# A change to a kernel

A Trainium2 kernel in raw Bass. Each change is traced through the code before it is run; then its result is given, and at the end why.

## The inputs

From the reference program:

~~~python
kernel_name = 'mk_adj_seq_d1_adj_r2_2232e3'
_drawn_inputs = setup_inputs
def setup_inputs(seed: int=0):
    np.random.seed(seed)
    _w = jnp.asarray
    def _rec_inputs():
        import jax
        import jax.numpy as jnp
        _gk = jax.random.key(seed)
        x = -0.0005207 + 1.001 * jax.random.normal(jax.random.fold_in(_gk, 1), (64, 128, 256), jnp.float32)
        _a = jax.random.bernoulli(jax.random.fold_in(_gk, 2), 0.0625, (64, 128, 128))
        _a = jnp.logical_or(_a, jnp.swapaxes(_a, -1, -2))
        _a = jnp.logical_or(_a, jnp.eye(128, dtype=bool))
        adj = _a.astype(jnp.int32)
        return (x, adj)
    x, adj = _rec_inputs()
    def _L0_gnn_setup():
        import jax, jax.numpy as jnp
        import numpy as np
        B, S, D, H = (2, 1024, 256, 8)
        HD = D // H
        EPS = 1e-05
        def _ln(x, g, b):
            mu = jnp.mean(x, axis=-1, keepdims=True)
            var = jnp.mean((x - mu) ** 2, axis=-1, keepdims=True)
            return (x - mu) * jax.lax.rsqrt(var + EPS) * g + b
        key = jax.random.key(seed)
        ks = jax.random.split(key, 16)
        x = jax.random.normal(ks[0], (B, S, D), dtype=jnp.float32)
        adj = jax.random.randint(ks[1], (B, S, S), 0, 2, dtype=jnp.int32)
        adj = adj.at[:, jnp.arange(S), jnp.arange(S)].set(1)
        edge_attr = jax.random.normal(ks[2], (B, S, S), dtype=jnp.float32)
        sc = 1.0 / np.sqrt(D)
        p = lambda k, shp: jax.random.normal(k, shp, dtype=jnp.float32) * sc
        return {'x': x, 'adj_matrix': adj, 'edge_attr_matrix': edge_attr, 'ln1_g': jnp.ones((D,)), 'ln1_b': jnp.zeros((D,)), 'ln2_g': jnp.ones((D,)), 'ln2_b': jnp.zeros((D,)), 'wq': p(ks[3], (D, D)), 'bq': jnp.zeros((D,)), 'wk': p(ks[4], (D, D)), 'bk': jnp.zeros((D,)), 'wv': p(ks[5], (D, D)), 'bv': jnp.zeros((D,)), 'wo': p(ks[6], (D, D)), 'bo': jnp.zeros((D,)), 'w1': p(ks[7], (D, 4 * D)), 'b1': jnp.zeros((4 * D,)), 'w2': p(ks[8], (4 * D, D)), 'b2': jnp.zeros((D,))}
    _L0_gnn_all = _L0_gnn_setup()
    _L0_gnn_in = {k: v for k, v in _L0_gnn_all.items() if k in ('ln1_g', 'ln1_b', 'ln2_g', 'ln2_b', 'wq', 'bq', 'wk', 'bk', 'wv', 'bv', 'wo', 'bo', 'w1', 'b1', 'w2', 'b2')}
    del _L0_gnn_all
    return {'x': x, 'adj': adj, 'L0_gnn_ln1_g': _L0_gnn_in['ln1_g'], 'L0_gnn_ln1_b': _L0_gnn_in['ln1_b'], 'L0_gnn_ln2_g': _L0_gnn_in['ln2_g'], 'L0_gnn_ln2_b': _L0_gnn_in['ln2_b'], 'L0_gnn_wq': _L0_gnn_in['wq'], 'L0_gnn_bq': _L0_gnn_in['bq'], 'L0_gnn_wk': _L0_gnn_in['wk'], 'L0_gnn_bk': _L0_gnn_in['bk'], 'L0_gnn_wv': _L0_gnn_in['wv'], 'L0_gnn_bv': _L0_gnn_in['bv'], 'L0_gnn_wo': _L0_gnn_in['wo'], 'L0_gnn_bo': _L0_gnn_in['bo'], 'L0_gnn_w1': _L0_gnn_in['w1'], 'L0_gnn_b1': _L0_gnn_in['b1'], 'L0_gnn_w2': _L0_gnn_in['w2'], 'L0_gnn_b2': _L0_gnn_in['b2']}
def setup_inputs(seed=0):
    import zlib
    import numpy as np
    out = dict(_drawn_inputs(seed))
    spreads = {'L0_gnn_ln1_g': (1.0, 0.2),
     'L0_gnn_ln1_b': (0.0, 0.1),
     'L0_gnn_ln2_g': (1.0, 0.2),
     'L0_gnn_ln2_b': (0.0, 0.1),
     'L0_gnn_bq': (0.0, 0.267),
     'L0_gnn_bk': (0.0, 0.8),
     'L0_gnn_bv': (0.0, 0.1),
     'L0_gnn_bo': (0.0, 0.1),
     'L0_gnn_b1': (0.0, 0.1),
     'L0_gnn_b2': (0.0, 0.1)}
    factors = {}
    for name, (base, spread) in spreads.items():
        noise = np.random.default_rng([zlib.crc32(name.encode()), seed]).standard_normal(out[name].shape)
        drawn = base * np.exp(spread * noise) if base else spread * noise
        out[name] = jnp.asarray(drawn.astype(out[name].dtype))
    for name, factor in factors.items():
        out[name] = (out[name] * factor).astype(out[name].dtype)
    return out
~~~

## The kernel

This version passes the check below. Parts that the changes do not touch are left out, as marked.

~~~python
from contextlib import ExitStack
import concourse.bass as bass
from concourse import mybir
ALU = mybir.AluOpType
ACT = mybir.ActivationFunctionType
F32 = mybir.dt.float32
F32R = mybir.dt.float32r
I32 = mybir.dt.int32
P = 128
D = 256
DC = D // P
NH = 8
HD = D // NH
HC = P // HD
FF = 4 * D
# ... lines 16 to 21 stand in the diff
UNIT = 8
def gnn_layer(nc, x, adj, ln1_g, ln1_b, ln2_g, ln2_b, wq, bq, wk, bk, wv, bv, wo, bo, w1, b1, w2, b2, out):
    NG = x.shape[0] // GG
    xs = x.rearrange("b s d -> (b s) d")
    adjs = adj.rearrange("b s t -> (b s) t")
    outs = out.rearrange("b s d -> (b s) d")
    ROWS = T // UNIT
    with ExitStack() as ctx:
        def sb(name, shape, dt=F32):
            return ctx.enter_context(nc.sbuf_tensor(name, shape, dt))
        def sem(name):
            return ctx.enter_context(nc.semaphore(name))
# ... lines 34 to 39 left out
        bias_col = sb("bias_col", [P, 3 * DC + FC])
        bq_scaled = sb("bq_scaled", [P, DC])
        bo_row = sb("bo_row", [P, D])
        b2_row = sb("b2_row", [P, D])
        ident = sb("ident", [P, P])
# ... lines 45 to 52 left out
        mv1 = sb("mv1", [P, GG, 2])
        ve1 = sb("ve1", [P, GG])
        rs1 = sb("rs1", [P, GG])
        nx = sb("nx", [P, GG, D])
        nxT_hi = sb("nxT_hi", [P, DC, T], F32R)
        nxT_lo = sb("nxT_lo", [P, DC, T], F32R)
        qT = sb("qT", [P, DC, T])
        kT = sb("kT", [P, DC, T])
        v = sb("v", [P, GG, D])
# ... lines 62 to 68 stand in the diff
        probT = sb("probT", [P, NH, P])
        rT = sb("rT", [P, DC, P])
        oT = sb("oT", [P, DC, P])
        oT_hi = sb("oT_hi", [P, DC, P], F32R)
        oT_lo = sb("oT_lo", [P, DC, P], F32R)
        x1 = sb("x1", [P, GG, D])
        st2 = sb("st2", [P, GG, 6])
        mv2 = sb("mv2", [P, GG, 2])
# ... lines 77 to 94 stand in the diff
        s_bcol, d_bcol, s_bo, d_bo = sem("s_bcol"), sem("d_bcol"), sem("s_bo"), sem("d_bo")
        d_st1, d_mv1, p_ve1, p_rs1, d_nx = sem("d_st1"), sem("d_mv1"), sem("p_ve1"), sem("p_rs1"), sem("d_nx")
        s_nxT, a_nxT, d_nxT = sem("s_nxT"), sem("a_nxT"), sem("d_nxT")
        s_qk, a_qk, s_v, d_v = sem("s_qk"), sem("a_qk"), sem("s_v"), sem("d_v")
        d_adj, d_bias, p_xbo = sem("d_adj"), sem("d_bias"), sem("p_xbo")
        s_score, d_score, a_prob = sem("s_score"), sem("d_score"), sem("a_prob")
        s_probT, a_probT, d_probT = sem("s_probT"), sem("a_probT"), sem("d_probT")
        d_rinv, d_rwide, s_rT, a_rT = sem("d_rinv"), sem("d_rwide"), sem("s_rT"), sem("a_rT")
        s_oT, d_oT, a_oThi, d_oTlo = sem("s_oT"), sem("d_oT"), sem("a_oThi"), sem("d_oTlo")
        s_proj, d_x1, d_st2, d_mv2 = sem("s_proj"), sem("d_x1"), sem("d_st2"), sem("d_mv2")
        p_ve2, p_rs2, d_n2, p_x1b2 = sem("p_ve2"), sem("p_rs2"), sem("d_n2"), sem("p_x1b2")
        s_n2T, a_n2T, d_n2T = sem("s_n2T"), sem("a_n2T"), sem("d_n2T")
        s_up, a_h, d_hhi, d_hlo, s_down, d_y = (sem("s_up"), sem("a_h"), sem("d_hhi"), sem("d_hlo"),
                                                sem("s_down"), sem("d_y"))
        PER = UNIT // GG
        HALF = UNIT // DC
        def wait(eng, semaphore, value):
            if not isinstance(value, int) or value > 0:
                eng.wait_ge(semaphore, value)
        def split_product(psum, w, n_from, n_to, a_hi, a_lo, k, first, last, skip=False):
            for t, (l, r) in enumerate(((lo[w], a_hi), (hi[w], a_lo), (hi[w], a_hi))):
                mm = nc.tensor.matmul(psum, l[:, k, n_from:n_to], r, start=first and t == 0, stop=last and t == 2)
            return mm
        def split_product_rows(psum, a_hi, a_lo, w, k, first, last, skip=False):
            for t, (l, r) in enumerate(((a_hi, lo[w]), (a_lo, hi[w]), (a_hi, hi[w]))):
                mm = nc.tensor.matmul(psum, l, r[:, k, :], start=first and t == 0, stop=last and t == 2,
# ... lines 121 to 133 stand in the diff
                sp.dma_start(x_in[:, :, :], xs[bass.ds(g * ROWS, T), :].rearrange("(j p) d -> p j d", p=P)).then_inc(dma_x, 16)
            def load_adj(g):
                sp.dma_start(adj_in[:, :, :], adjs[bass.ds(g * ROWS, T), :].rearrange("(j p) d -> p j d", p=P)).then_inc(dma_adj, 16)
            load_x(0)
            with nc.allow_non_contiguous_dma(reason="vectors onto partitions, once"):
                for n, vec in enumerate((ln1_g, ln1_b, ln2_g, ln2_b)):
                    sp.dma_start(ln_cols[:, n, :], vec.rearrange("(k p) -> p k", p=P)).then_inc(dma_small, 16)
                for n, vec in enumerate((bq, bk, bv, b1)):
                    k = vec.shape[0] // P
                    sp.dma_start(bias_in[:, DC * n:DC * n + k], vec.rearrange("(k p) -> p k", p=P)).then_inc(dma_small, 16)
            for dst, vec in ((bo_row, bo), (b2_row, b2)):
                sp.dma_start(dst[:, :], vec.rearrange("(a d) -> a d", a=1).to_broadcast([P, D])).then_inc(dma_small, 16)
            for n, w in (("wq", wq), ("wk", wk), ("wv", wv)):
                sp.dma_start(raw[n][:, :, :], w.rearrange("(k p) n -> p k n", p=P)).then_inc(dma_qkv, 16)
# ... lines 148 to 175 stand in the diff
        def _(pool):
            pool.memset(ident[:, :], 0.0).then_inc(p_const, 1)
            pool.memset(eps_t[:, :], EPS).then_inc(p_const, 1)
            pool.memset(mhalf[:, :], -0.5).then_inc(p_const, 1)
            pool.wait_ge(p_const, 3)
            pool.affine_select(out=ident[:, :], in_=ident[:, :], compare_op=ALU.not_equal, fill=1.0, base=0,
                               pattern=[[-1, P]], channel_multiplier=1).then_inc(p_ident, 1)
            def rstd(mv, ve, rs, js, d_mv, p_ve, p_rs, at, inc):
                j0, j1 = js
                pool.wait_ge(d_mv, at)
                pool.tensor_tensor(ve[:, j0:j1], mv[:, j0:j1, 1], eps_t[:, j0:j1], ALU.add).then_inc(p_ve, inc)
                pool.wait_ge(p_ve, at)
# ... lines 188 to 213 stand in the diff
            pe.wait_ge(dma_small, 160)
            pe.wait_ge(dma_qkv, 48)
            pe.wait_ge(dma_rest, 48)
            col = 0
            for n, ln_b, chunks in (("wq", 1, DC), ("wk", 1, DC), ("wv", 1, DC), ("w1", 3, FC)):
                for m in range(chunks):
                    for k in range(DC):
                        mm = nc.tensor.matmul(att[:, 0, col:col + 1], raw[n][:, k, m * P:(m + 1) * P],
                                              ln_cols[:, ln_b, k:k + 1], start=(k == 0), stop=(k == DC - 1))
                    col += 1
            mm.then_inc(s_bcol, 1)
            pe.wait_ge(d_bcol, 1)
            for k in range(DC):
                mm = nc.tensor.matmul(att[:, 1, 0:D], bias_col[:, 2 * DC + k:2 * DC + k + 1].to_broadcast([P, P]),
# ... lines 228 to 236 stand in the diff
                    mm = nc.tensor.transpose(step[:, k, j * P:(j + 1) * P], nx[:, j, k * P:(k + 1) * P], ident[:, :])
                mm.then_inc(s_nxT, HALF)
            def project_qk(ga, m):
                if m == 0:
# ... lines 241 to 285 stand in the diff
                    p0 = (hh % HC) * HD
                    mm = nc.tensor.matmul(att[p0:p0 + HD, 3, (hh // HC) * P:(hh // HC + 1) * P],
                                          v[:, j, hh * HD:(hh + 1) * HD], probT[:, hh, :], start=True, stop=True,
                                          tile_position=(0, p0))
                mm.then_inc(s_oT, PER)
            def project_out(g, j):
                pe.wait_ge(a_rT, g + PER * (j + 1))
                pe.wait_ge(d_oTlo, g + PER * (j + 1))
                for k in range(DC):
# ... lines 295 to 365 stand in the diff
            act.wait_ge(dma_small, 160)
            act.wait_ge(dma_qkv, 48)
            for n in ("wq", "wk", "wv"):
                for k in range(DC):
                    w = act.activation(hi[n][:, k, :], raw[n][:, k, :], ACT.Identity, scale=ln_cols[:, 0, k:k + 1])
# ... lines 371 to 373 left out
            for k in range(DC):
                w = act.activation(hi["w1"][:, k, :], raw["w1"][:, k, :], ACT.Identity, scale=ln_cols[:, 2, k:k + 1])
            w.then_inc(a_whi, 1)
            act.copy(hi["w2"][:, :, :], raw["w2"][:, :, :]).then_inc(a_whi, 1)
            def nxT_high(ga, k):
                act.wait_ge(s_nxT, ga + HALF * (k + 1))
# ... lines 380 to 390 stand in the diff
                act.copy(n2T_hi[:, k, :], step[:, k, :]).then_inc(a_n2T, HALF)
            def gelu(gc, c):
                act.wait_ge(s_up, gc + c + 1)
                if c >= 2:
                    act.wait_ge(d_hlo, gc + c - 1)
                act.activation(h[:, c % 2, :], step[:, c % 2, :], ACT.Gelu,
                               bias=bias_col[:, 3 * DC + c:3 * DC + c + 1]).then_inc(a_h, 1)
            def softmax(g, j):
# ... lines 399 to 410 stand in the diff
                act.wait_ge(d_oT, g + PER * (j + 1))
                act.copy(oT_hi[:, :, :], oT[:, :, :]).then_inc(a_oThi, PER)
            act.wait_ge(d_bcol, 2)
            for k in range(DC):
# ... lines 415 to 450 stand in the diff
            def low(out_, full, high):
                return dve.tensor_tensor(out_, full, high.bitcast(F32), ALU.subtract)
            def ln_stats(src, st, mv, js, d_st, d_mv, at, inc):
# ... lines 454 to 456 left out
                dve.wait_ge(d_st, at)
# ... lines 458 to 461 left out
            def ln1_stats(ga):
                dve.wait_ge(dma_x, 2 * ga + 16)
                ln_stats(x_in, st1, mv1, range(GG), d_st1, d_mv1, ga + UNIT, UNIT)
            def ln1_apply(ga):
                dve.wait_ge(p_rs1, ga + UNIT)
                for j in range(GG):
                    i = dve.tensor_scalar(nx[:, j, :], x_in[:, j, :], mv1[:, j, 0:1], rs1[:, j:j + 1],
                                          ALU.subtract, ALU.mult)
                i.then_inc(d_nx, UNIT)
# ... lines 471 to 479 stand in the diff
                dve.scalar_tensor_tensor(out=adj_e[:, :, :], in0=adj_in[:, :, :], scalar=0.1, in1=adj_in[:, :, :],
                                         op0=ALU.mult, op1=ALU.mult).then_inc(d_adj, HALF)
                dve.wait_ge(d_adj, ga + UNIT)
                dve.scalar_tensor_tensor(out=edge_bias[:, :, :], in0=adj_m[:, :, :], scalar=MASKED, in1=adj_e[:, :, :],
                                         op0=ALU.mult, op1=ALU.add).then_inc(d_bias, UNIT)
            def score_max(g, j):
# ... lines 486 to 495 left out
            def sums_inverse(g, j):
                dve.wait_ge(a_prob, g + PER * (j + 1))
                dve.reciprocal(rinv[:, :], lsum[:, :]).then_inc(d_rinv, PER)
                dve.wait_ge(d_rinv, g + PER * (j + 1))
                dve.tensor_copy(r_wide[:, :].rearrange("p (h d) -> p h d", h=NH),
                                rinv[:, :].unsqueeze(2).to_broadcast([P, NH, HD])).then_inc(d_rwide, PER)
            def probT_out(g, j):
                dve.wait_ge(s_probT, g + PER * (j + 1))
                dve.tensor_copy(probT[:, 4:8, :], att[:, 1, :].rearrange("p (h q) -> p h q", h=4)).then_inc(d_probT, PER)
            def normalise(g, j):
                dve.wait_ge(s_oT, g + PER * (j + 1))
                dve.wait_ge(a_rT, g + PER * (j + 1))
                dve.tensor_tensor(oT[:, :, :], att[:, 3, 0:D].rearrange("p (c q) -> p c q", c=DC), rT[:, :, :],
                                  ALU.mult).then_inc(d_oT, PER)
                dve.wait_ge(a_oThi, g + PER * (j + 1))
                low(oT_lo[:, :, :], oT[:, :, :], oT_hi[:, :, :]).then_inc(d_oTlo, PER)
            def residual(g, j):
                dve.wait_ge(p_xbo, g + PER * (j + 1))
                wait(dve, p_x1b2, g - UNIT + PER * (j + 1))
                dve.wait_ge(s_proj, g + PER * (j + 1))
                dve.tensor_tensor(x1[:, j, :], att[:, 2, D:2 * D], x_bo[:, j, :], ALU.add).then_inc(d_x1, PER)
                dve.wait_ge(d_x1, g + PER * (j + 1))
                ln_stats(x1, st2, mv2, (j,), d_st2, d_mv2, g + PER * (j + 1), PER)
            def ln2_apply(g, j):
                dve.wait_ge(p_rs2, g + PER * (j + 1))
                dve.tensor_scalar(n2[:, j, :], x1[:, j, :], mv2[:, j, 0:1], rs2[:, j:j + 1], ALU.subtract,
                                  ALU.mult).then_inc(d_n2, PER)
            def n2T_low(gc, k):
                dve.wait_ge(a_n2T, gc + HALF * (k + 1))
# ... lines 525 to 543 stand in the diff
                dve.wait_ge(a_whi, m + 1)
                for k in range(DC):
# ... lines 546 to 548 left out
            ln1_apply(0)
            dve.wait_ge(s_bcol, 1)
            dve.tensor_tensor(bias_col[:, :], att[:, 0, 0:3 * DC + FC], bias_in[:, :], ALU.add).then_inc(d_bcol, 1)
            dve.wait_ge(d_bcol, 1)
            dve.tensor_scalar(bq_scaled[:, :], bias_col[:, 0:DC], SCALE, None, ALU.mult).then_inc(d_bcol, 1)
            dve.wait_ge(s_bo, 1)
            dve.tensor_tensor(bo_row[:, :], att[:, 1, 0:D], bo_row[:, :], ALU.add).then_inc(d_bo, 1)
            for k in range(DC):
                nxT_low(0, k)
# ... lines 558 to 615 stand in the diff
_OUTS = [((64, 128, 256), 'float32')]
def kernel(**inputs):
# ... lines 618 to 634 left out
~~~

## The check

Each version is built for the chip and then run in the instruction-level simulator with its race detector on. The run must end, and the outputs must be finite and agree with the reference within bounds. A version can fail by a data race, a semaphore race, a deadlock, NaN or inf, wrong values, a read of memory that it has not written, or a refusal by the build. The simulator fills memory that was never written with NaN and refuses most reads of bytes that still belong to an earlier tile. The race detector takes semaphore waits and drains, with what follows from them, as order. Queue order serves between TensorE's matmuls and transposes, except in the row-tile case below; on another engine it does not order a compute instruction's write after an earlier compute instruction's read, whatever the distance. It also counts as data races, when nothing orders them, two engines on one PSUM bank and 32-partition quadrant, reads included; two matmuls from different row tiles of one tiling mode into one bank and quadrant; and two Pool instructions in which different Q7 cores both read or both write the same 16 partitions, the cores being counted from each operand's start partition. A wait on an engine's compute instruction covers its earlier compute instructions. Most reads of SBUF or PSUM bytes last written under another tensor's name are refused, padding included.

## Change 1, to the kernel above

~~~diff
--- before.py
+++ after.py
@@ -16,6 +16,7 @@
 FC = FF // P
 GG = 4
 T = GG * P
+HB = 4
 EPS = 1e-5
 SCALE = float(HD) ** -0.5
 MASKED = 1e30
@@ -62,7 +63,7 @@
         x_bo = sb("x_bo", [P, GG, D])
         sneg = sb("sneg", [P, NH, P])
         mneg = sb("mneg", [P, NH])
-        prob = sb("prob", [P, NH, P])
+        prob = sb("prob", [P, 2, NH, P])
         lsum = sb("lsum", [P, NH])
         rinv = sb("rinv", [P, NH])
         r_wide = sb("r_wide", [P, D])
@@ -77,18 +78,18 @@
         ve2 = sb("ve2", [P, GG])
         rs2 = sb("rs2", [P, GG])
         n2 = sb("n2", [P, GG, D])
-        x1_b2 = sb("x1_b2", [P, GG, D])
+        x1_b2 = sb("x1_b2", [P, 2 * GG * D])
         n2T_hi = sb("n2T_hi", [P, DC, T], F32R)
         n2T_lo = sb("n2T_lo", [P, DC, T], F32R)
         h = sb("h", [P, 2, T])
-        h_hi = sb("h_hi", [P, 2, T], F32R)
-        h_lo = sb("h_lo", [P, 2, T], F32R)
+        h_hi = sb("h_hi", [P, HB, T], F32R)
+        h_lo = sb("h_lo", [P, HB, T], F32R)
         y = sb("y", [P, GG, D])
         att = ctx.enter_context(nc.psum_tensor("att", [P, 4, 512], F32))
         step = ctx.enter_context(nc.psum_tensor("step", [P, 2, 512], F32))
         mlp = ctx.enter_context(nc.psum_tensor("mlp", [P, 2, 512], F32))
         dma_small, dma_qkv, dma_rest = sem("dma_small"), sem("dma_qkv"), sem("dma_rest")
-        d_alone, sp_alone = sem("d_alone"), sem("sp_alone")
+        d_alone, sp_alone, p_alone = sem("d_alone"), sem("sp_alone"), sem("p_alone")
         dma_x, dma_adj, dma_out = sem("dma_x"), sem("dma_adj"), sem("dma_out")
         p_ident, p_const = sem("p_ident"), sem("p_const")
         a_whi, d_wlo = sem("a_whi"), sem("d_wlo")
@@ -121,13 +122,14 @@
                                       skip_group_check=skip)
             return mm
         block = ctx.enter_context(nc.Block())
+        FIRST, LAST = 3, NG - 2
         def pipeline(eng, body):
-            body(0, a=True, c=False)
-            with eng.Fori(UNIT, UNIT * (NG - 3) + 1, UNIT) as base:
-                body(base)
-            body(UNIT * (NG - 2), load=False)
-            body(UNIT * (NG - 1), a=False, load=False)
-            body(UNIT * NG, a=False, b=False, load=False)
+            for i in range(FIRST):
+                body(UNIT * i, lambda k: 0 <= i + k < NG)
+            with eng.Fori(UNIT * FIRST, UNIT * LAST + 1, UNIT) as base:
+                body(base, lambda k: True)
+            for i in range(LAST + 1, NG + 2):
+                body(UNIT * i, lambda k: 0 <= i + k < NG)
         @block.sync
         def _(sp):
             def load_x(g):
@@ -148,28 +150,20 @@
             load_adj(0)
             for n, w in (("wo", wo), ("w1", w1), ("w2", w2)):
                 sp.dma_start(raw[n][:, :, :], w.rearrange("(k p) n -> p k n", p=P)).then_inc(dma_rest, 16)
-            sp.wait_ge(d_nx, UNIT)
-            sp.wait_ge(p_xbo, UNIT)
-            load_x(UNIT)
-            sp.wait_ge(d_bias, UNIT)
-            load_adj(UNIT)
-            def body(base, a=True, b=True, c=True, load=True):
-                if c:
-                    wait(sp, d_y, base)
+            def body(base, has):
+                if has(1):
+                    sp.wait_ge(d_nx, base + UNIT)
+                    sp.wait_ge(p_xbo, base + UNIT)
                     sp.sem_inc(sp_alone, 1)
-                    sp.dma_start(outs[bass.ds((base - UNIT) * ROWS, T), :].rearrange("(j p) d -> p j d", p=P),
+                    load_x(base + UNIT)
+                    sp.wait_ge(d_bias, base + UNIT)
+                    sp.sem_inc(sp_alone, 1)
+                    load_adj(base + UNIT)
+                if has(-2):
+                    sp.wait_ge(d_y, base - UNIT)
+                    sp.sem_inc(sp_alone, 1)
+                    sp.dma_start(outs[bass.ds((base - 2 * UNIT) * ROWS, T), :].rearrange("(j p) d -> p j d", p=P),
                                  y[:, :, :]).then_inc(dma_out, 16)
-                if load:
-                    sp.wait_ge(d_nx, base + 2 * UNIT)
-                    sp.wait_ge(p_xbo, base + 2 * UNIT)
-                    sp.sem_inc(sp_alone, 1)
-                    if c:
-                        sp.wait_ge(dma_out, 2 * base)
-                    sp.sem_inc(sp_alone, 1)
-                    load_x(base + 2 * UNIT)
-                    sp.wait_ge(d_bias, base + 2 * UNIT)
-                    sp.sem_inc(sp_alone, 1)
-                    load_adj(base + 2 * UNIT)
             pipeline(sp, body)
             sp.wait_ge(dma_out, 16 * NG)
         @block.gpsimd
@@ -188,26 +182,42 @@
                 pool.tensor_tensor(rs[:, j0:j1], ve[:, j0:j1], mhalf[:, j0:j1], ALU.pow).then_inc(p_rs, inc)
             def add_bo(ga, j):
                 wait(pool, d_x1, ga - UNIT + PER * (j + 1))
+                pool.wait_ge(dma_x, 2 * ga + 16)
                 pool.tensor_tensor(x_bo[:, j, :], x_in[:, j, :], bo_row[:, :], ALU.add).then_inc(p_xbo, PER)
+            def add_b2(g, j):
+                pool.wait_ge(d_x1, g + PER * (j + 1))
+                wait(pool, d_y, g - UNIT)
+                pool.sem_inc(p_alone, 1)
+                pool.tensor_tensor(x1_b2[:, bass.ds(((g // UNIT) % 2) * (GG * D) + j * D, D)], x1[:, j, :],
+                                   b2_row[:, :], ALU.add).then_inc(p_x1b2, PER)
+            def rstd2(g, j):
+                rstd(mv2, ve2, rs2, (j, j + 1), d_mv2, p_ve2, p_rs2, g + PER * (j + 1), PER)
             rstd(mv1, ve1, rs1, (0, GG), d_mv1, p_ve1, p_rs1, UNIT, UNIT)
             pool.wait_ge(d_bo, 1)
-            pool.wait_ge(dma_x, 16)
             for j in range(GG):
                 add_bo(0, j)
-            def body(base, a=True, b=True, c=True, load=True):
-                for j in range(GG):
-                    if b:
-                        rstd(mv2, ve2, rs2, (j, j + 1), d_mv2, p_ve2, p_rs2, base + PER * (j + 1), PER)
-                    if j == 1 and a:
-                        rstd(mv1, ve1, rs1, (0, GG), d_mv1, p_ve1, p_rs1, base + 2 * UNIT, UNIT)
-                if b:
-                    for j in range(GG):
-                        if j == 0:
-                            wait(pool, d_y, base)
-                        pool.tensor_tensor(x1_b2[:, j, :], x1[:, j, :], b2_row[:, :], ALU.add).then_inc(p_x1b2, PER)
-                if a:
-                    for j in range(GG):
-                        add_bo(base + UNIT, j)
+            def body(base, has):
+                if has(-1):
+                    rstd2(base - UNIT, 3)
+                    if has(0):
+                        add_bo(base, 3)
+                    add_b2(base - UNIT, 3)
+                if has(0):
+                    rstd2(base, 0)
+                if has(1):
+                    rstd(mv1, ve1, rs1, (0, GG), d_mv1, p_ve1, p_rs1, base + 2 * UNIT, UNIT)
+                    add_bo(base + UNIT, 0)
+                if has(0):
+                    rstd2(base, 1)
+                    add_b2(base, 0)
+                    add_b2(base, 1)
+                if has(1):
+                    add_bo(base + UNIT, 1)
+                if has(0):
+                    rstd2(base, 2)
+                    add_b2(base, 2)
+                if has(1):
+                    add_bo(base + UNIT, 2)
             pipeline(pool, body)
         @block.tensor
         def _(pe):
@@ -228,9 +238,9 @@
                                       raw["wo"][:, k, :], start=(k == 0), stop=(k == DC - 1))
             mm.then_inc(s_bo, 1)
             pe.wait_ge(p_ident, 1)
-            def nx_transpose(ga, k, free, at):
-                if free is not None:
-                    wait(pe, free, at)
+            def nx_transpose(ga, k, freed=None):
+                if freed is not None:
+                    pe.wait_ge(a_h, freed)
                 if k == 0:
                     pe.wait_ge(d_nx, ga + UNIT)
                 for j in range(GG):
@@ -241,45 +251,45 @@
                     pe.wait_ge(d_nxT, ga + UNIT)
                 if m >= 2:
                     pe.wait_ge(a_qk, ga + PER * (m - 1))
-                w, c0 = ("wq", "wk")[m // DC], (m % DC) * P
+                w, c0 = ("wq", "wk")[m % 2], (m // 2) * P
                 for k in range(DC):
                     mm = split_product(step[:, m % 2, :], w, c0, c0 + P, nxT_hi[:, k, :], nxT_lo[:, k, :], k,
                                        k == 0, k == DC - 1)
                 mm.then_inc(s_qk, PER)
-            def project_v(ga, j):
-                if j < 2:
-                    pe.wait_ge(a_qk, ga + PER * (j + 3))
-                else:
-                    pe.wait_ge(d_v, ga + PER * (j - 1))
+            def project_v(g, j):
+                if j == 3:
+                    pe.wait_ge(a_rT, g + PER * 2)
+                to = att[:, 2 if j == 3 else 3, D:2 * D]
                 for k in range(DC):
-                    mm = split_product_rows(step[:, j % 2, 0:D], nxT_hi[:, k, j * P:(j + 1) * P],
+                    mm = split_product_rows(to, nxT_hi[:, k, j * P:(j + 1) * P],
                                             nxT_lo[:, k, j * P:(j + 1) * P], "wv", k, k == 0, k == DC - 1)
                 mm.then_inc(s_v, PER)
             def scores(g, j):
-                if j == 0:
-                    pe.wait_ge(a_qk, g + UNIT)
-                wait(pe, d_x1, g + PER * j)
+                wait(pe, d_x1, g + PER * (j - 1))
                 for hh in range(NH):
+                    if j == 0 and hh % HC == 0:
+                        pe.wait_ge(a_qk, g + 2 * PER * (hh // HC + 1))
                     r0 = (hh % HC) * HD
                     mm = nc.tensor.matmul(att[:, hh % 4, (hh // 4) * P:(hh // 4 + 1) * P],
                                           qT[r0:r0 + HD, hh // HC, j * P:(j + 1) * P],
                                           kT[r0:r0 + HD, hh // HC, j * P:(j + 1) * P], start=True, stop=True,
                                           tile_position=(r0, 0))
                 mm.then_inc(s_score, PER)
-            def prob_transpose(g, j):
-                pe.wait_ge(d_score, g + PER * (j + 1))
+            def prob_transpose(g, j, others):
+                if others is not None:
+                    pe.wait_ge(d_score, others)
                 for half in range(2):
                     pe.wait_ge(a_prob, g + PER * j + half + 1)
                     for i in range(4):
-                        mm = nc.tensor.transpose(att[:, half, i * P:(i + 1) * P], prob[:, 4 * half + i, :], ident[:, :])
+                        mm = nc.tensor.transpose(att[:, half, i * P:(i + 1) * P], prob[:, j % 2, 4 * half + i, :],
+                                                 ident[:, :])
                     mm.then_inc(s_probT, 1)
                 pe.wait_ge(d_rwide, g + PER * (j + 1))
                 for c in range(DC):
                     mm = nc.tensor.transpose(att[:, 2, c * P:(c + 1) * P], r_wide[:, c * P:(c + 1) * P], ident[:, :])
                 mm.then_inc(s_rT, PER)
-            def weigh_values(g, j):
-                if j == 0:
-                    pe.wait_ge(d_v, g + UNIT)
+            def weigh_values(g, j, last_v):
+                pe.wait_ge(d_v, last_v)
                 pe.wait_ge(a_probT, g + PER * (j + 1))
                 pe.wait_ge(d_probT, g + PER * (j + 1))
                 for hh in range(NH):
@@ -295,71 +305,129 @@
                     mm = split_product_rows(att[:, 2, D:2 * D], oT_hi[:, k, :], oT_lo[:, k, :], "wo", k,
                                             k == 0, k == DC - 1)
                 mm.then_inc(s_proj, PER)
-            def n2_transpose(gc, k, free, at):
-                pe.wait_ge(free, at)
+            def n2_transpose(gc, k, freed):
+                if freed is not None:
+                    pe.wait_ge(a_h, freed)
                 if k == 0:
                     pe.wait_ge(d_n2, gc + UNIT)
                 for j in range(GG):
                     mm = nc.tensor.transpose(step[:, k, j * P:(j + 1) * P], n2[:, j, k * P:(k + 1) * P], ident[:, :])
                 mm.then_inc(s_n2T, HALF)
-            def mlp_up(gc, c):
+            def mlp_up(gc, c, projected=None):
                 if c == 0:
                     pe.wait_ge(d_n2T, gc + UNIT)
-                if c >= 2:
+                if c in (2, 3, 4, 7):
                     pe.wait_ge(a_h, gc + c - 1)
+                if projected is not None:
+                    pe.wait_ge(a_qk, projected)
                 for k in range(DC):
                     mm = split_product(step[:, c % 2, :], "w1", c * P, (c + 1) * P, n2T_hi[:, k, :], n2T_lo[:, k, :], k,
                                        k == 0, k == DC - 1)
                 mm.then_inc(s_up, 1)
             def mlp_down(gc, c):
+                if c == 0:
+                    wait(pe, d_y, gc)
                 pe.wait_ge(d_hlo, gc + c + 1)
                 for j in range(GG):
                     mm = split_product_rows(mlp[:, j // 2, (j % 2) * D:(j % 2 + 1) * D],
-                                            h_hi[:, c % 2, j * P:(j + 1) * P], h_lo[:, c % 2, j * P:(j + 1) * P],
+                                            h_hi[:, c % HB, j * P:(j + 1) * P], h_lo[:, c % HB, j * P:(j + 1) * P],
                                             "w2", c, c == 0 and j % 2 == 0, c == FC - 1, skip=True)
                 mm.then_inc(s_down, 1)
             pe.wait_ge(d_wlo, 3)
             for k in range(DC):
-                nx_transpose(0, k, None, 0)
+                nx_transpose(0, k)
             for m in range(2 * DC):
                 project_qk(0, m)
-            for j in range(GG):
-                project_v(0, j)
             pe.wait_ge(d_wlo, 6)
             pe.wait_ge(d_bo, 1)
-            up, down = lambda c: ("up", c), lambda c: ("down", c)
-            FILL = [
-                [[("n2T", 0), ("n2T", 1)], [up(0)], [up(1)], [down(0), up(2)]],
-                [[down(1), up(3)], [down(2), up(4)], [down(3)], [up(5)]],
-                [[down(4), up(6)], [down(5), up(7)], [down(6)], [("nxT", 0), ("nxT", 1)]],
-                [[down(7), ("qk", 0)], [("qk", 1)], [("qk", 2)], [("qk", 3)] + [("v", j) for j in range(GG)]],
-            ]
-            def body(base, a=True, b=True, c=True, load=True):
-                def fill(kinds):
-                    for kind, n in kinds:
-                        if kind == "n2T" and c:
-                            if b:
-                                n2_transpose(base - UNIT, n, d_v, base + PER * (n + 3))
-                            else:
-                                n2_transpose(base - UNIT, n, a_h, base - 2 * UNIT + FC - 1 + n)
-                        if kind == "up" and c:
-                            mlp_up(base - UNIT, n)
-                        if kind == "down" and c:
-                            mlp_down(base - UNIT, n)
-                        if kind == "nxT" and a:
-                            if c:
-                                nx_transpose(base + UNIT, n, a_h, base - UNIT + FC - 1 + n)
-                            else:
-                                nx_transpose(base + UNIT, n, d_v, base + PER * (n + 3))
-                        if kind == "qk" and a:
-                            project_qk(base + UNIT, n)
-                        if kind == "v" and a:
-                            project_v(base + UNIT, n)
-                for j in range(GG):
-                    for stage, filling in zip((scores, prob_transpose, weigh_values, project_out), FILL[j]):
-                        if b:
-                            stage(base, j)
-                        fill(filling)
+            def body(base, has):
+                before, ahead, two_ago = base - UNIT, base + UNIT, base - 2 * UNIT
+                def after_scores(j):
+                    return base + PER * (j + 1) if has(0) else None
+                if has(0):
+                    scores(base, 0)
+                if has(-2):
+                    mlp_up(two_ago, 5, base + UNIT if has(0) else None)
+                    mlp_up(two_ago, 6)
+                if has(-1):
+                    prob_transpose(before, 3, after_scores(0))
+                if has(-2):
+                    mlp_down(two_ago, 3)
+                if has(0):
+                    if not has(-1):
+                        pe.wait_ge(d_score, base + PER)
+                    project_v(base, 0)
+                if has(-1):
+                    weigh_values(before, 3, base + PER if has(0) else base)
+                if has(-2):
+                    mlp_down(two_ago, 4)
+                if has(-1):
+                    project_out(before, 3)
+                if has(-2):
+                    mlp_up(two_ago, 7)
+                if has(0):
+                    if not has(-1):
+                        pe.wait_ge(d_v, base + PER)
+                    scores(base, 1)
+                if has(-2):
+                    mlp_down(two_ago, 5)
+                if has(-1):
+                    for k in range(DC):
+                        n2_transpose(before, k, base - 2 * UNIT + 7 + k if has(-2) else None)
+                if has(0):
+                    prob_transpose(base, 0, after_scores(1))
+                if has(-2):
+                    mlp_down(two_ago, 6)
+                if has(0):
+                    project_v(base, 1)
+                    weigh_values(base, 0, base + 2 * PER)
+                if has(-2):
+                    mlp_down(two_ago, 7)
+                if has(-1):
+                    mlp_up(before, 0)
+                if has(0):
+                    project_out(base, 0)
+                if has(-1):
+                    mlp_up(before, 1)
+                if has(0):
+                    scores(base, 2)
+                if has(-1):
+                    mlp_up(before, 2)
+                    mlp_up(before, 3)
+                if has(0):
+                    prob_transpose(base, 1, after_scores(2))
+                if has(-1):
+                    mlp_down(before, 0)
+                if has(0):
+                    project_v(base, 3)
+                    project_v(base, 2)
+                    weigh_values(base, 1, base + UNIT)
+                if has(-1):
+                    mlp_down(before, 1)
+                if has(0):
+                    project_out(base, 1)
+                if has(-1):
+                    mlp_up(before, 4)
+                if has(0):
+                    scores(base, 3)
+                if has(1):
+                    nx_transpose(ahead, 0, before + 5 if has(-1) else None)
+                    nx_transpose(ahead, 1)
+                if has(-1):
+                    mlp_down(before, 2)
+                if has(0):
+                    prob_transpose(base, 2, after_scores(3))
+                if has(1):
+                    project_qk(ahead, 0)
+                if has(0):
+                    weigh_values(base, 2, base + UNIT)
+                if has(1):
+                    project_qk(ahead, 1)
+                if has(0):
+                    project_out(base, 2)
+                if has(1):
+                    project_qk(ahead, 2)
+                    project_qk(ahead, 3)
             pipeline(pe, body)
         @block.scalar
         def _(act):
@@ -380,11 +448,11 @@
                 act.copy(nxT_hi[:, k, :], step[:, k, :]).then_inc(a_nxT, HALF)
             def qk_out(ga, m):
                 act.wait_ge(s_qk, ga + PER * (m + 1))
-                if m < DC:
-                    i = act.activation(qT[:, m, :], step[:, m % 2, :], ACT.Identity, bias=bq_scaled[:, m:m + 1],
-                                       scale=SCALE)
+                c = m // 2
+                if m % 2 == 0:
+                    i = act.activation(qT[:, c, :], step[:, 0, :], ACT.Identity, bias=bq_scaled[:, c:c + 1], scale=SCALE)
                 else:
-                    i = act.activation(kT[:, m - DC, :], step[:, m % 2, :], ACT.Identity, bias=bias_col[:, m:m + 1])
+                    i = act.activation(kT[:, c, :], step[:, 1, :], ACT.Identity, bias=bias_col[:, DC + c:DC + c + 1])
                 i.then_inc(a_qk, PER)
             def n2T_high(gc, k):
                 act.wait_ge(s_n2T, gc + HALF * (k + 1))
@@ -399,12 +467,13 @@
                 for half in range(2):
                     act.wait_ge(d_score, g + PER * j + half + 1)
                     for hh in range(4 * half, 4 * half + 4):
-                        i = act.activation(prob[:, hh, :], sneg[:, hh, :], ACT.Exp, bias=mneg[:, hh:hh + 1],
+                        i = act.activation(prob[:, j % 2, hh, :], sneg[:, hh, :], ACT.Exp, bias=mneg[:, hh:hh + 1],
                                            scale=-1.0, accum_out=lsum[:, hh:hh + 1])
                     i.then_inc(a_prob, 1)
             def probT_out(g, j):
                 act.wait_ge(s_probT, g + PER * j + 1)
                 act.copy(probT[:, 0:4, :], att[:, 0, :].rearrange("p (h q) -> p h q", h=4)).then_inc(a_probT, PER)
+            def rT_out(g, j):
                 act.wait_ge(s_rT, g + PER * (j + 1))
                 act.copy(rT[:, :, :], att[:, 2, 0:D].rearrange("p (c q) -> p c q", c=DC)).then_inc(a_rT, PER)
             def oT_high(g, j):
@@ -415,36 +484,58 @@
                 nxT_high(0, k)
             for m in range(2 * DC):
                 qk_out(0, m)
-            def body(base, a=True, b=True, c=True, load=True):
-                for j in range(GG):
-                    gc, ga = base - UNIT, base + UNIT
-                    if c and j == 0:
-                        for k in range(DC):
-                            n2T_high(gc, k)
-                    if b:
-                        softmax(base, j)
-                    if a and j == 3:
-                        qk_out(ga, 0)
-                    if b:
-                        probT_out(base, j)
-                    if c and j < 3:
-                        gelu(gc, (0, 3, 6)[j])
-                    if c and j in (1, 2):
-                        gelu(gc, (0, 4, 7)[j])
-                    if a and j == 3:
-                        qk_out(ga, 1)
-                    if b:
-                        oT_high(base, j)
-                    if c and j < 2:
-                        gelu(gc, (1, 5)[j])
-                    if c and j == 0:
-                        gelu(gc, 2)
-                    if a and j == 2:
-                        for k in range(DC):
-                            nxT_high(ga, k)
-                    if a and j == 3:
-                        qk_out(ga, 2)
-                        qk_out(ga, 3)
+            def body(base, has):
+                before, ahead, two_ago = base - UNIT, base + UNIT, base - 2 * UNIT
+                if has(0):
+                    softmax(base, 0)
+                if has(-1):
+                    probT_out(before, 3)
+                    rT_out(before, 3)
+                if has(-2):
+                    gelu(two_ago, 5)
+                if has(-1):
+                    oT_high(before, 3)
+                if has(-2):
+                    gelu(two_ago, 6)
+                    gelu(two_ago, 7)
+                if has(0):
+                    softmax(base, 1)
+                    probT_out(base, 0)
+                if has(-1):
+                    n2T_high(before, 0)
+                    n2T_high(before, 1)
+                if has(0):
+                    rT_out(base, 0)
+                    oT_high(base, 0)
+                if has(-1):
+                    gelu(before, 0)
+                    gelu(before, 1)
+                if has(0):
+                    softmax(base, 2)
+                    probT_out(base, 1)
+                    rT_out(base, 1)
+                if has(-1):
+                    gelu(before, 2)
+                if has(0):
+                    oT_high(base, 1)
+                if has(-1):
+                    gelu(before, 3)
+                    gelu(before, 4)
+                if has(1):
+                    nxT_high(ahead, 0)
+                    nxT_high(ahead, 1)
+                if has(0):
+                    softmax(base, 3)
+                    probT_out(base, 2)
+                    rT_out(base, 2)
+                if has(1):
+                    qk_out(ahead, 0)
+                if has(0):
+                    oT_high(base, 2)
+                if has(1):
+                    qk_out(ahead, 1)
+                    qk_out(ahead, 2)
+                    qk_out(ahead, 3)
             pipeline(act, body)
         @block.vector
         def _(dve):
@@ -471,9 +562,9 @@
             def nxT_low(ga, k):
                 dve.wait_ge(a_nxT, ga + HALF * (k + 1))
                 low(nxT_lo[:, k, :], step[:, k, :], nxT_hi[:, k, :]).then_inc(d_nxT, HALF)
-            def v_out(ga, j):
-                dve.wait_ge(s_v, ga + PER * (j + 1))
-                dve.tensor_copy(v[:, j, :], step[:, j % 2, 0:D]).then_inc(d_v, PER)
+            def v_out(g, j):
+                dve.wait_ge(s_v, g + PER * ((0, 1, 3, 2)[j] + 1))
+                dve.tensor_copy(v[:, j, :], att[:, 2 if j == 3 else 3, D:2 * D]).then_inc(d_v, PER)
             def edges(ga):
                 dve.wait_ge(dma_adj, 2 * ga + 16)
                 dve.tensor_scalar(adj_m[:, :, :], adj_in[:, :, :], 0.0, 1.0, ALU.is_gt, ALU.subtract).then_inc(d_adj, HALF)
@@ -525,19 +616,19 @@
                 low(n2T_lo[:, k, :], step[:, k, :], n2T_hi[:, k, :]).then_inc(d_n2T, HALF)
             def h_split(gc, c):
                 dve.wait_ge(a_h, gc + c + 1)
-                if c >= 2:
-                    dve.wait_ge(s_down, gc + c - 1)
-                dve.tensor_copy(h_hi[:, c % 2, :], h[:, c % 2, :]).then_inc(d_hhi, 1)
+                if c >= HB:
+                    dve.wait_ge(s_down, gc + c - HB + 1)
+                dve.tensor_copy(h_hi[:, c % HB, :], h[:, c % 2, :]).then_inc(d_hhi, 1)
                 dve.wait_ge(d_hhi, gc + c + 1)
-                low(h_lo[:, c % 2, :], h[:, c % 2, :], h_hi[:, c % 2, :]).then_inc(d_hlo, 1)
-            def y_out(gc, load):
+                low(h_lo[:, c % HB, :], h[:, c % 2, :], h_hi[:, c % HB, :]).then_inc(d_hlo, 1)
+            def y_out(gc):
                 dve.wait_ge(s_down, gc + UNIT)
                 dve.wait_ge(p_x1b2, gc + UNIT)
-                if not load:
-                    wait(dve, dma_out, 2 * gc)
+                wait(dve, dma_out, 2 * gc)
                 for half in range(2):
+                    resid = x1_b2[:, bass.ds(((gc // UNIT) % 2) * (GG * D) + half * 2 * D, 2 * D)]
                     dve.tensor_tensor(y[:, 2 * half:2 * half + 2, :], mlp[:, half, :].rearrange("p (j d) -> p j d", j=2),
-                                      x1_b2[:, 2 * half:2 * half + 2, :], ALU.add).then_inc(d_y, HALF)
+                                      resid.rearrange("p (j d) -> p j d", j=2), ALU.add).then_inc(d_y, HALF)
             ln1_stats(0)
             dve.wait_ge(dma_small, 160)
             for m, n in enumerate(("wq", "wk", "wv")):
@@ -558,58 +649,90 @@
             edges(0)
             dve.wait_ge(a_whi, 4)
             low(lo["wo"][:, :, :], raw["wo"][:, :, :], hi["wo"][:, :, :]).then_inc(d_wlo, 1)
-            for j in range(GG):
-                v_out(0, j)
             dve.wait_ge(a_whi, 6)
             for k in range(DC):
                 i = dve.scalar_tensor_tensor(out=lo["w1"][:, k, :], in0=raw["w1"][:, k, :], scalar=ln_cols[:, 2, k:k + 1],
                                              in1=hi["w1"][:, k, :].bitcast(F32), op0=ALU.mult, op1=ALU.subtract)
             i.then_inc(d_wlo, 1)
             low(lo["w2"][:, :, :], raw["w2"][:, :, :], hi["w2"][:, :, :]).then_inc(d_wlo, 1)
-            def body(base, a=True, b=True, c=True, load=True):
-                gc, ga = base - UNIT, base + UNIT
-                for j in range(GG):
-                    if b:
-                        score_max(base, j)
-                    if c and j == 0:
-                        for k in range(DC):
-                            n2T_low(gc, k)
-                    if a and j == 1:
-                        ln1_stats(ga)
-                    if c and j == 2:
-                        h_split(gc, 5)
-                    if c and j == 3:
-                        y_out(gc, load)
-                    if b:
-                        sums_inverse(base, j)
-                    if a and j == 2:
-                        ln1_apply(ga)
-                    if b:
-                        probT_out(base, j)
-                    if c and j in (1, 2):
-                        h_split(gc, (0, 3, 6)[j])
-                    if b:
-                        normalise(base, j)
-                    if c and j < 3:
-                        h_split(gc, (0, 4, 7)[j])
-                    if b:
-                        residual(base, j)
-                    if c and j == 0:
-                        h_split(gc, 1)
-                    if a and j == 3:
-                        v_out(ga, 0)
-                        v_out(ga, 1)
-                    if b:
-                        ln2_apply(base, j)
-                    if c and j == 0:
-                        h_split(gc, 2)
-                    if a and j == 2:
-                        for k in range(DC):
-                            nxT_low(ga, k)
-                    if a and j == 3:
-                        v_out(ga, 2)
-                        v_out(ga, 3)
-                        edges(ga)
+            def body(base, has):
+                before, ahead, two_ago = base - UNIT, base + UNIT, base - 2 * UNIT
+                if has(0):
+                    score_max(base, 0)
+                if has(-1):
+                    probT_out(before, 3)
+                if has(0):
+                    v_out(base, 0)
+                if has(-1):
+                    normalise(before, 3)
+                if has(-2):
+                    h_split(two_ago, 5)
+                if has(-1):
+                    residual(before, 3)
+                if has(-2):
+                    h_split(two_ago, 6)
+                if has(0):
+                    sums_inverse(base, 0)
+                if has(-1):
+                    ln2_apply(before, 3)
+                if has(-2):
+                    h_split(two_ago, 7)
+                if has(0):
+                    score_max(base, 1)
+                    probT_out(base, 0)
+                if has(-1):
+                    n2T_low(before, 0)
+                    n2T_low(before, 1)
+                if has(0):
+                    v_out(base, 1)
+                    normalise(base, 0)
+                    sums_inverse(base, 1)
+                    residual(base, 0)
+                if has(1):
+                    ln1_stats(ahead)
+                if has(-1):
+                    h_split(before, 0)
+                if has(0):
+                    ln2_apply(base, 0)
+                if has(0):
+                    score_max(base, 2)
+                if has(-2):
+                    y_out(two_ago)
+                if has(0):
+                    probT_out(base, 1)
+                if has(-1):
+                    h_split(before, 1)
+                if has(0):
+                    v_out(base, 3)
+                    v_out(base, 2)
+                    normalise(base, 1)
+                if has(-1):
+                    h_split(before, 2)
+                if has(0):
+                    residual(base, 1)
+                    sums_inverse(base, 2)
+                    ln2_apply(base, 1)
+                if has(1):
+                    ln1_apply(ahead)
+                if has(0):
+                    score_max(base, 3)
+                if has(1):
+                    nxT_low(ahead, 0)
+                    nxT_low(ahead, 1)
+                if has(0):
+                    probT_out(base, 2)
+                if has(-1):
+                    h_split(before, 3)
+                if has(0):
+                    normalise(base, 2)
+                    sums_inverse(base, 3)
+                    residual(base, 2)
+                if has(-1):
+                    h_split(before, 4)
+                if has(0):
+                    ln2_apply(base, 2)
+                if has(1):
+                    edges(ahead)
             pipeline(dve, body)
 _INS = ['x', 'adj'] + ['L0_gnn_' + n for n in ('ln1_g', 'ln1_b', 'ln2_g', 'ln2_b', 'wq', 'bq', 'wk', 'bk', 'wv', 'bv',
                                               'wo', 'bo', 'w1', 'b1', 'w2', 'b2')]
~~~

### Trace

1. The hunks in order.
   - `HB = 4` is added.
   - `prob` gets two slots (`j % 2`), `x1_b2` two halves, and `h_hi`/`h_lo` four slots.
   - Semaphore `p_alone` is new.
   - `pipeline` peels three trips in front and runs `NG - 1`, `NG` and `NG + 1` at the end, with `has(k)` as guard.
   - SP loads one graph ahead and stores two graphs back.
   - Pool splits `add_bo`, `add_b2` and `rstd2`.
   - TensorE moves `project_v` from `step` to `att` banks 2 and 3 (columns 256:512), changes the waits of `nx_transpose`, `scores`, `prob_transpose`, `weigh_values`, `n2_transpose` and `mlp_up`, and gets a new body.
   - ScalarE splits out `rT_out` and reorders `qk_out`.
   - VectorE changes `v_out`, `h_split` and `y_out`, with a new body.

2. Space. Growth per partition is 4 KiB (`prob`), 4 KiB (`x1_b2`) and 8 KiB (`h_hi`, `h_lo`), so 16 KiB. Some allocations are left out. The weights as raw/hi/lo come to about 72 KiB and the rest to about 112 KiB, so the limit of about 208 KiB is not close.

3. Trip guards. With NG = 64 the peeled trips are 0, 1, 2, the loop runs 3 to 62, and the tail is 63, 64, 65. On trip 64 `has(0)` is false while `has(-1)` and `has(-2)` hold. On trip 65 only `has(-2)` holds, with `two_ago` = graph 63.

4. Can `prob[:, j % 2]` be overwritten early? Softmax(base,2) follows `rT_out(base, 0)`, whose `s_rT` wait covers all of `prob_transpose(base, 0)`. Softmax(base,0) follows the previous trip's `rT_out(…, 2)`. Both slots are free when written.

5. `lsum` and `r_wide`. `score_max(j+1)` follows `sums_inverse(j)` on VectorE, so softmax's `d_score` wait covers the read of `lsum`. `sums_inverse(base, 1)` follows `normalise(base, 0)`, which waits `a_rT`, hence the transpose that read `r_wide`. The other rows repeat this.

6. `att` banks. `scores(base, 0)` waits `d_x1` for `base - 2`, the residual of row 2. The ScalarE reads of that row were waited through `a_probT` and `a_rT`. `project_v(base, 0)` writes bank 3 after `d_score >= base + 2`, and `weigh_values(before, 3, base + PER)` waits `v_out(base, 0)`. `project_v(base, 3)` writes bank 2 after `a_rT >= g + 4`, with residual(base,0) covered by the wait of `scores(base, 2)`. The `s_v` order 0,1,3,2 agrees with `(0, 1, 3, 2)[j] + 1`. No two engines meet there.

7. `x1_b2` and `y`. `add_b2(g, j)` waits `d_y >= g - UNIT`, so `y_out(g - 2U)` has freed the half. `y_out(two_ago)` waits `dma_out >= 2 * gc`, the stores of earlier graphs. `mlp_down(…, 0)` waits `d_y >= gc`, so the accumulator was read. The runtime `(g // UNIT) % 2` offset depends on the builder, and no printed line shows it refused.

8. Waiting cycles. On a middle trip, `add_bo(base, 3)` needs residual(before,3), which needs `p_xbo` of `before`, given a trip earlier. `load_x(base + UNIT)` then follows, then `ln1_stats(ahead)` and `rstd`. `gelu(two_ago, 5..7)` need h_split 3, 4 and 5, all earlier in queue order. No circle appears.

9. `step` on a middle trip. Up 5 writes `step[1]` and up 6 `step[0]`. The wait `projected` = `base + UNIT` on `a_qk` covers `qk_out(base, 3)` and the ScalarE work before it. Up 7 waits `a_h >= gc + 6`, so gelu 5 is done. `n2_transpose` waits +7 and +8, gelu 6 and 7. `nx_transpose(ahead, 0)` waits `before + 5`, gelu 4.

10. `step` on the tail trips. The call is `mlp_up(two_ago, 5, base + UNIT if has(0) else None)`, and the internal wait is only for `c in (2, 3, 4, 7)`. So with `has(0)` false, ups 5 and 6 carry no wait at all. What then covers the last readers, gelu 3 on `step[1]` and gelu 4 on `step[0]`?

11. Trip 64, graph 62. On trip 63 TensorE ran `weigh_values(base, 2, ...)`, waiting `a_probT` from `probT_out(base, 2)`. On ScalarE that comes after `gelu(before, 3)` and `gelu(before, 4)`, so graph 62 is covered indirectly.

12. Trip 65, graph 63. On trip 64 `has(0)` and `has(1)` are false, so after the `before` = 63 layer norm TensorE issues only up 0, 1, 2, 3, down 0, down 1, up 4, down 2. Let gc = 504. The waits are up 2: `a_h >= 505`; up 3: 506; up 4: 507; downs 0 to 2: `d_hlo >= 505`, 506, 507. `a_h >= 507` means gelus 0, 1 and 2. `d_hlo >= 507` means h_split(2), which itself waits `a_h >= 507`. Gelu 3 raises `a_h` to 508 and gelu 4 to 509.

13. Trip 65 begins on TensorE with up 5 straight after down 2. Its matmuls write `step[:, 1, :]`, which gelu 3 reads as `step[:, c % 2, :]`. Up 6 then writes `step[:, 0, :]`, which gelu 4 reads. Both have no wait between, and down 3 with its `d_hlo >= 508` comes after them.

14. Could another path order them? VectorE runs h_split 2 before h_split 3 and waits nothing from gelu 3 by then. The `d_y` wait of down 0 concerns graph 62. No `a_probT`, `a_qk` or `a_rT` wait lies in that stretch. Down 2's time may let gelu 3 finish in practice, but elapsed time is not a wait. The Trainium skill's PSUM page states that a TensorE write and a ScalarE read on one bank and quadrant must be kept apart by semaphore, by bank × quadrant.

15. `h_hi` and `n2T`, briefly: h_split(c) for c >= 4 waits `s_down >= gc + c - 3`; for c < 4 the gelu chain runs through `s_up`, after all downs of the older graph. `n2_transpose` follows up 7 of the older graph. These hold.

16. Ranking. Everything up to trip 64 is ordered by the printed waits. On the final trip ups 5 and 6 of the last graph are unordered against the gelu 3 and gelu 4 reads of the same PSUM bytes, on every schedule. The expected failure is a data race on `step`, reported even if the values come out right.

Verdict before the run: it fails with a data race (chance of passing: 6 in 100).

### Result

The version failed with a data race.

~~~text
PsumBankConflict: PSUM bank conflict (core 0): PE WRITE(att) and the earlier DVE READ(att) both use PSUM bank 2, partitions 0-31, and nothing orders them: the earlier instruction is DVE instruction #2229 and engine PE is only synchronized with DVE instructions through #2228.
Prior Instruction I-4139 : DVE TensorTensor out=[dt.float32@x1_set+512:[[1024, 128], [1, 256]]] in=[dt.float32@att_set+1280:[[2048, 128], [1, 256]], dt.float32@x_bo_set+512:[[1024, 128], [1, 256]]] op=AluOpType.add  update:S[d_x1]+=2
Current Instruction I-2273 :  PE Matmult wait:S[d_rwide]>=128 out=[dt.float32@att_set+1024:[[2048, 128], [1, 128]]] in=[dt.float32@ident_set:[[128, 128], [1, 128]], dt.float32@r_wide_set:[[256, 128], [1, 128]]] start_tensor_calc=True stop_tensor_calc=True is_transpose=True tile_size=(128, 128) tile_position=(0, 0) 
~~~

## Trying a fix

TensorE's write to `att` bank 2 is the `r_wide` transpose; VectorE's earlier read is `residual` row 2. `NG` is 64 // 4 = 16, not step 3's 64, so `d_rwide >= 128` is `prob_transpose(before, 3, ...)` on trip 16. `sums_inverse(base, 3)` precedes `residual(base, 2)` on VectorE, so that wait misses the read. On earlier trips `scores(base, 0)` waits `d_x1 >= base - PER`. With `has(0)` false, the change's new body drops that wait, and `after_scores(0)` gives None. The call needs the same wait there; placing it before the call spares other trips. The same slip stands in steps 10 to 13, on trip 17: `mlp_up` 5 and 6 lack `a_h` waits when `projected` is None. Restoring `c >= 2` orders them behind gelus 3 and 4.

~~~diff
--- before.py
+++ after.py
@@ -317,5 +317,5 @@
                 if c == 0:
                     pe.wait_ge(d_n2T, gc + UNIT)
-                if c in (2, 3, 4, 7):
+                if c >= 2:
                     pe.wait_ge(a_h, gc + c - 1)
                 if projected is not None:
@@ -351,4 +351,6 @@
                     mlp_up(two_ago, 6)
                 if has(-1):
+                    if not has(0):
+                        pe.wait_ge(d_x1, base - PER)
                     prob_transpose(before, 3, after_scores(0))
                 if has(-2):
~~~

The wait for 126 on `d_x1` covers `residual` row 2 of the last group, and TensorE issued its `project_out` a trip earlier, so no circle forms. Ups 5 and 6 wait for gelus 3 and 4, also issued a trip earlier. No space is added. The run had reached trip 16, so the loop's order is largely exercised; the remaining risk is another missing wait on trips 16 and 17, and the final values. Chance of passing: 85 in 100.

The patched version passed the check.

The pass confirms the two hunks together; neither was tested alone, so no run shows that `c >= 2` is needed, and the patched version was not run on a chip. The patch cures the fault. It orders more than it must on trip 16: the `prob` transposes into banks 0 and 1 also wait, though only bank 2 needs it. The wait could stand just before the `r_wide` transposes instead.

## Why change 1 failed

The deciding rule stands in the Trainium skill's PSUM page: a TensorE write and a VectorE read on one bank and quadrant need a semaphore between them, even where the columns differ. In the earlier passing kernel, `scores(g, 3)` waited `d_x1 >= g + 6` before the same transposes. A chip would be harmed whenever the two overlap: collision error and, mostly, wrong data in the reader.

The trace in hindsight. The trace foretold a data race, but not the one reported: steps 10 to 13 and 16 named `step` in `mlp_up`, and the run stopped on bank 2 of `att`.

Step 3, "NG = 64": NG is 16, the loop runs 3 to 14 and the tail is 15, 16, 17. Steps 11 to 13 inherit this: their graph 63 is group 15, and gc 504 is 120.

Step 6, "No two engines meet there": on trip 16 they do.

Step 12, "issues only up 0": downs 6 and 7 of group 14 come first.

Step 16, "Everything up to trip 64 is ordered": its counterpart, trip 16, fails first.

The second race named, ups 5 and 6 of the last group, follows from the code but no run showed it.

Step 2 rested partly on left-out allocations.

To carry over. When a software pipeline guards stages by trip, list for each drain trip the waits that vanish with the skipped stages, and check that another wait still orders each remaining access that they covered. For a PSUM write, look at the other engines' earlier accesses to its bank and quadrant, whatever the columns.
